# A change to a kernel

A Trainium2 kernel in raw Bass. Each change is traced through the code before it is run; then its result is given, and at the end why.

## The inputs

From the reference program:

~~~python
kernel_name = 'mk_perceiver_d1_seqx_r4_8da7d9'
~~~

The reference program's inputs, by name, type and shape:

~~~text
x: float32 [2, 256, 512]
ctx_512: float32 [2, 4096, 128]
L0_xattn_Wq: float32 [2048, 512]
L0_xattn_w_kc_q: float32 [16, 128, 384]
L0_xattn_w_kc_kv: float32 [16, 128, 128]
L0_xattn_W_qr: float32 [16, 384, 64]
L0_xattn_W_kr: float32 [16, 128, 64]
L0_xattn_Wo: float32 [512, 2048]
L0_attn_Wq: float32 [512, 512]
L0_attn_Wk: float32 [512, 512]
L0_attn_Wv: float32 [512, 512]
L0_attn_Wo: float32 [512, 512]
L0_ffn_wq_gate: int32 [1408, 512]
L0_ffn_s_gate: float32 [1408]
L0_ffn_wq_up: int32 [1408, 512]
L0_ffn_s_up: float32 [1408]
L0_ffn_wq_down: int32 [512, 1408]
L0_ffn_s_down: float32 [512]
~~~

## The kernel

This version passes the check below. Parts that the changes do not touch are left out, as marked.

~~~python
from contextlib import ExitStack
import numpy as np
import concourse.bass as bass
from concourse import mybir
# ... lines 5 to 10 stand in the diff
AX_X = mybir.AxisListType.X
P = 128
B, S, D = 2, 256, 512
NT = B * S // P
DC = D // P
H = 16
L = 4096
DCQ, R = 384, 64
QC = DCQ // P
CHUNK = 1024
NCH = L // CHUNK
HALF = 512
LB = L // P
TPH = S // P
NSTEP = NCH * TPH
PIECE = 512
NP = L // PIECE
HID = 1408
HC = HID // P
DK = D // H
# ... lines 31 to 34 left out
EXP_BITS = 0x7F800000
EXP_ONE = 1 << 23
# ... lines 37 to 42 stand in the diff
        def sem(name):
            return stack.enter_context(nc.semaphore(name))
        def sb(st, name, shape, dt=F32):
            return st.enter_context(nc.sbuf_tensor(name, shape, dt))
        ps_s = stack.enter_context(nc.psum_tensor("ps_s", [P, 4, HALF], F32))
        ps_t = stack.enter_context(nc.psum_tensor("ps_t", [P, 2, HALF], F32))
        ps_o = stack.enter_context(nc.psum_tensor("ps_o", [P, 2, HALF], F32))
        ident = sb(stack, "ident", [P, P])
        with ExitStack() as st:
            wgu_raw = sb(st, "wgu_raw", [P, HC * 2 * DC * P], I32)
        with ExitStack() as st:
            wgu = sb(st, "wgu", [P, HC * 2 * DC * P], F32R)
        arena = sb(stack, "arena", [P, 2 * H * B * S])
        qctx = arena[:, 0:H * B * S]
        wo_abs = arena[:, H * B * S:2 * H * B * S]
        with ExitStack() as st:
# ... lines 59 to 64 stand in the diff
        rstd = sb(stack, "rstd", [P, NT])
# ... lines 66 to 88 stand in the diff
                wq_hi = sb(st, "wq_hi", [P, 2, DC, P], F32R)
                wkcq_s = sb(st, "wkcq_s", [P, 2, DCQ])
                wqr_s = sb(st, "wqr_s", [P, 2, 2, QC, R])
                wkr_s = sb(st, "wkr_s", [P, 2, P])
                wkckv_s = sb(st, "wkckv_s", [P, 2, P])
                wot_s = sb(st, "wot_s", [P, 2, D])
                cosq = sb(st, "cosq", [P, QC, S])
# ... lines 96 to 110 stand in the diff
                nmax = sb(st, "nmax", [P, 2, NCH])
                nrow = sb(st, "nrow", [P, 2, 1])
                rsum = sb(st, "rsum", [P, 2, NCH])
                alpha = sb(st, "alpha", [P, 2, NCH])
                weigh = sb(st, "weigh", [P, 2, NCH])
                junk = sb(st, "junk", [P, 2, NCH])
                pair_sum = sb(st, "pair_sum", [P, 2])
                lsum = sb(st, "lsum", [P, 2, 1])
# ... lines 119 to 126 stand in the diff
            wdn_raw = sb(st, "wdn_raw", [P, HC, D], I32)
        with ExitStack() as st:
            wdn = sb(st, "wdn", [P, HC, D], F32R)
            yn = sb(st, "yn", [P, 2, D])
            nT_hi = sb(st, "nT_hi", [P, DC, TPH, P], F32R)
            nT_lo = sb(st, "nT_lo", [P, DC, TPH, P], F32R)
# ... lines 133 to 136 left out
            vtok = sb(st, "vtok", [P, TPH, NG, DK])
            same = sb(st, "same", [P, TPH, 4, P])
            gact = ctxT[:, 0:4, :].rearrange("p (i a) s -> p i (a s)", i=2)
            hid = ctxT[:, 4:8, :].rearrange("p (i a) s -> p i (a s)", i=2)
            dsc = ctxT[:, 8:12, :].rearrange("p a s -> p (a s)")
# ... lines 142 to 148 stand in the diff
        x_again = sem("x_again")
# ... lines 150 to 156 left out
        const_ok = sem("const_ok")
# ... lines 158 to 171 left out
        c_done = sem("c_done")
        qhk_ok = sem("qhk_ok")
        qr_ok = sem("qr_ok")
        d_ok = sem("d_ok")
        qabs_ok = sem("qabs_ok")
# ... lines 177 to 188 stand in the diff
        m_done = sem("m_done")
        exp_done = sem("exp_done")
# ... lines 191 to 193 left out
        pv_done = sem("pv_done")
# ... lines 195 to 197 left out
        weigh_ok = sem("weigh_ok")
        pair_ok = sem("pair_ok")
        o_used = sem("o_used")
# ... lines 201 to 206 stand in the diff
        wgu_in = [sem(f"wgu_in{j}") for j in range(HC)]
# ... lines 208 to 231 left out
        block = stack.enter_context(nc.Block())
        x_v = x.rearrange("b (u p) d -> p (b u) d", p=P)
        out_v = out.rearrange("b (u p) d -> p (b u) d", p=P)
# ... lines 235 to 243 stand in the diff
            return p_both[:, n % RING, 1, :]
        def bank(item):
            i = TAIL.index(item) % BANKS
            return ps_s[:, i, :] if i < 4 else ps_t[:, i - 4, :] if i < 6 else ps_o[:, 0, :]
# ... lines 248 to 258 left out
        KN_DONE = B * NP
        NCHUNK = NQT * NCH
        T0 = 4 * H
        @block.sync
        def _(sp):
# ... lines 264 to 300 left out
            for h in range(H - 2):
                refill(h, h % 2)
                if h < NP - 2:
                    sp.wait_ge(krope, 4 * (h + 1))
                    load_turn(h + 2, h % 2)
                if h >= 4 and h % 2 == 0:
                    sp.wait_ge(c_done, h - 2)
                    load_rotated(h // 2)
            sp.wait_ge(c_done, H - 4)
            load_rotated(H // 2 - 1)
            def turn_exponents(n):
                if n >= TURNED:
                    sp.wait_ge(pv_done, n - TURNED + 1)
                sp.wait_ge(lo_done, n + 1)
# ... lines 315 to 330 stand in the diff
            sp.dma_start(sdn, s_dn.partition_broadcast(P)).then_inc(wdn_in, 16)
            n = 2 * DC * P
            for j in range(HC):
                sp.dma_start(wgu_raw[:, j * n:(j + 1) * n], w_gu[:, j * n:(j + 1) * n])\
                  .then_inc(wgu_in[j], 16)
            for t in range(NT):
                sp.wait_ge(y_ok, t + 1)
                sp.dma_start(out_v[:, t, :], xres[:, t, :]).then_inc(y_out, 16)
            sp.wait_ge(y_out, 16 * NT)
        @block.gpsimd
        def _(pool):
# ... lines 342 to 348 stand in the diff
            pool.wait_ge(period_ok, 1)
# ... lines 350 to 352 left out
            def inverse_root(t0, n, done):
                pool.wait_ge(var_ok, done)
# ... lines 355 to 363 left out
            def kv_rope(p, i, k):
# ... lines 365 to 369 left out
                for a in range(2):
                    nc.gpsimd.tensor_tensor(rot[:, :, :, a, :], halves[:, :, :, 1 - a, :],
                                            sn[:, :, a, :].unsqueeze(1).to_broadcast([P, B, PIECE // P, P // 2]),
                                            ALU.mult).then_inc(krope, 1)
                pool.drain()
                nc.gpsimd.tensor_tensor(kv, kv, cs_k[:, i, 0, :].unsqueeze(1).to_broadcast([P, B, PIECE]),
                                        ALU.mult).then_inc(krope, 1)
                pool.drain()
                nc.gpsimd.tensor_tensor(kv, kv, krot[:, :, :], ALU.add).then_inc(krope, 1)
                pool.drain()
            with pool.Fori(0, NP // 2) as pair:
                for q in range(4):
# ... lines 382 to 409 stand in the diff
                nc.gpsimd.tensor_tensor(junk[:, i, :], alpha[:, i, :], rsum[:, i, :], ALU.mult).then_inc(row_ok, 1)
                pool.wait_ge(row_ok, 3 * t + 1)
                nc.gpsimd.tensor_tensor(pair_sum[:, :], junk[:, i, 0:2], junk[:, i, 2:4], ALU.add).then_inc(pair_ok, 1)
                pool.wait_ge(pair_ok, t + 1)
                nc.gpsimd.tensor_scalar(lsum[:, i, :], pair_sum[:, 0:1], pair_sum[:, 1:2], PSCALE, ALU.add,
                                        ALU.mult).then_inc(row_ok, 1)
# ... lines 416 to 418 left out
                nc.gpsimd.tensor_scalar(weigh[:, i, :], alpha[:, i, :], lrec[:, i, :], kunscale,
                                        ALU.mult, ALU.mult).then_inc(weigh_ok, 1)
            def sum_chunks(t):
                i = t % 2
                pool.wait_ge(o_used, t + 1)
                nc.gpsimd.tensor_tensor(osum[:, :, :], oscl[:, i, 0:2, :], oscl[:, i, 2:4, :],
                                        ALU.add).then_inc(ctx_half, 1)
                pool.drain()
# ... lines 427 to 442 stand in the diff
                    sum_chunks(t - 1)
                chunk_weights(t)
                if t % 2 and t // 2 < NP:
                    split_keys(1, t // 2)
            norm_root(("x", 0))
            sum_chunks(NQT - 1)
# ... lines 449 to 451 left out
        def _(act):
            act.wait_ge(x_in, 16)
            for q in range(4):
                cols = slice(q * L // 4, (q + 1) * L // 4)
                act.dma_start(kvr[:, :, cols], kv_v[:, :, cols]).then_inc(kv_in[q], 16)
            act.wait_ge(const_ok, 3)
            for c in range(DC):
                act.wait_ge(xnT_mm, c + 1)
                nc.scalar.copy(xnT_hi[:, c, :], ps_s[:, c, :]).then_inc(xnTh_ok, 1)
            act.wait_ge(mask_mm, 1)
            nc.scalar.copy(mask[:, :], ps_o[:, 0, 0:P]).then_inc(mask_ok, 1)
            def round_wq(i, k):
                act.wait_ge(wq_in[i], 16 * k)
                nc.scalar.copy(wq_hi[:, i, :, :], wq_s[:, i, :, :]).then_inc(wqh_ok, 1)
            def take_qhk(h, i):
                act.wait_ge(a_done, h + 1)
                nc.scalar.copy(qhk[:, i, :], ps_t[:, 0, :]).then_inc(qhk_ok, 1)
            def take_d(h):
                act.wait_ge(d_done, h + 1)
# ... lines 471 to 483 stand in the diff
            take_qhk(1, 1)
# ... lines 485 to 487 left out
            take_d(1)
# ... lines 489 to 513 stand in the diff
                act.wait_ge(exp_done, n + 1)
                nc.scalar.mul(p_hi(n), prob[:, n % 2, :], PSCALE).then_inc(hi_done, 1)
            def exponents(n):
                act.wait_ge(m_done, n + 1)
# ... lines 518 to 543 stand in the diff
                before = [FULL[m] for m in NORMS[:k] if m[1] % 2 == t % 2]
                if before:
                    act.wait_ge(full, max(before))
                nc.scalar.activation(yn[:, t % 2, :], xres[:, t, :], ACT.Identity, bias=nmr[:, t:t + 1],
                                     scale=rstd[:, t:t + 1]).then_inc(yn_ok, 1)
            def take(item, dst):
                act.wait_ge(full, FULL[item])
                nc.scalar.copy(dst, bank(item)).then_inc(act_free, 1)
# ... lines 552 to 554 left out
            def heads(name, p, n, dst):
# ... lines 556 to 566 left out
            def split_mix(m):
                act.wait_ge(wmix_in, 16 * 4)
                cols = slice(m * DC * D, (m + 1) * DC * D)
# ... lines 570 to 582 left out
            def shift_gu(j):
                n = 2 * DC * P
                act.wait_ge(wgu_in[j], 16)
                cols = slice(j * n, (j + 1) * n)
                nc.scalar.activation(wgu[:, cols], wgu_raw[:, cols], ACT.Copy, bias=-ZERO_POINT, scale=1.0).then_inc(wgu_ok, 1)
            def shift_down(k):
# ... lines 589 to 592 left out
                cols = slice(k * n, (k + 1) * n)
                nc.scalar.activation(w[:, cols], raw[:, cols], ACT.Copy, bias=-ZERO_POINT, scale=1.0).then_inc(wdn_ok, 1)
            def silu_gate(p, j):
# ... lines 596 to 599 left out
                nc.scalar.activation(gact[:, n % 2, :], bank(("gu", p, j))[:, 0:S], ACT.Silu,
                                     scale=sgu[:, j, 0:1]).then_inc(gact_ok, 1)
# ... lines 602 to 664 left out
        def _(dve):
# ... lines 666 to 710 left out
            for p in range(NP):
# ... lines 712 to 714 left out
            dve.wait_ge(kmax_ok, NP)
            nc.vector.tensor_reduce(kmax[:, NP:NP + 1], kmax[:, 0:NP], AX_X, ALU.max).then_inc(kmax_ok, 1)
# ... lines 717 to 742 stand in the diff
                                               in1=p_hi(n), op0=ALU.mult, op1=ALU.subtract).then_inc(lo_done, 1)
            def chunk_maximum(n):
                dve.wait_ge(s_done, n + 1)
# ... lines 746 to 772 stand in the diff
                dve.wait_ge(x_again, 16)
                if kind == "x":
                    dve.wait_ge(out_full, t + 1)
                    nc.vector.tensor_tensor(xres[:, t, :], ps_o[:, 1, :], xres[:, t, :], ALU.add).then_inc(out_free, 1)
                    dve.wait_ge(out_free, t + 1)
                else:
                    dve.wait_ge(full, FULL["mo", t])
                    nc.vector.tensor_tensor(xres[:, t, :], bank(("mo", t)), xres[:, t, :],
                                            ALU.add).then_inc(dve_free, 1)
                    dve.wait_ge(dve_free, FREE["mo", t])
                nc.vector.bn_stats(stats[:, t, :], xres[:, t, :]).then_inc(st_ln, 1)
                dve.wait_ge(st_ln, 2 * NT + 2 * k + 1)
# ... lines 785 to 804 stand in the diff
                    for a in range(4):
                        last = nc.vector.tensor_copy(by_head(kT, n, a, u), of_head(("k", p, n), a, u))
                last.then_inc(dve_free, 1)
            def half_values(p, n):
                dve.wait_ge(full, FULL["v", p, n])
                for u in range(TPH):
# ... lines 811 to 820 left out
            def mix_low(m):
                dve.wait_ge(wmixh_ok, m + 1)
                cols = slice(m * DC * D, (m + 1) * DC * D)
# ... lines 824 to 844 left out
            def hidden_low(p, j):
                n = HC * p + j
                dve.wait_ge(hh_ok, n + 1)
                cols = slice(j * S, (j + 1) * S)
# ... lines 849 to 908 left out
            finish(2)
# ... lines 910 to 916 stand in the diff
            for c in range(DC):
                for t in range(NT):
                    last = nc.tensor.transpose(ps_s[:, c, t * P:(t + 1) * P], xn[:, t, c * P:(c + 1) * P], ident[:, :])
                last.then_inc(xnT_mm, 1)
            pe.wait_ge(xnT_ok, DC)
            def q_head(h, i, first=False):
                pe.wait_ge(wq_ok, h + 1)
                if not first:
                    pe.wait_ge(qhk_ok, h)
# ... lines 926 to 940 left out
            def value_weights(h):
                pe.wait_ge(wrest_in[h % 2], 32 * (h // 2 + 1))
                if h:
                    pe.wait_ge(d_ok, h)
                nc.tensor.matmul(ps_o[:, 1, :], wkckv_s[:, h % 2, :], wot_s[:, h % 2, :],
                                 start=True, stop=True).then_inc(d_done, 1)
            def q_rotated(p):
                pe.wait_ge(wqr_in[p % 2], 32 * (p // 2 + 1))
# ... lines 949 to 955 stand in the diff
                                                qcos[:, (2 * p + i) % 3, c, :], start=(c == 0), stop=(c == QC - 1))
                last.then_inc(r_done, 1)
            def q_absorbed(p):
                pe.wait_ge(qr_ok, p + 1)
                if p:
# ... lines 961 to 970 stand in the diff
            value_weights(0)
# ... lines 972 to 974 left out
            for p in range(H // 2 - 1):
                q_wide(2 * p + 2, 0, p + 2)
# ... lines 977 to 1038 stand in the diff
                    pe.wait_ge(o_used, t - 1)
                if n < NCH:
                    pe.wait_ge(kn_done, 2 * (n + 1))
                elif n == NCHUNK // B:
                    pe.wait_ge(kn_done, KN_DONE)
# ... lines 1044 to 1070 stand in the diff
                    before = TAIL[k - BANKS]
                    pe.wait_ge(act_free if before[0] in ACT_TAKES or before[:2] in ACT_TAKES else dve_free, FREE[before])
                elif k == 6:
                    pe.wait_ge(o_used, NQT)
                else:
                    pe.wait_ge(exp_done, NCHUNK)
# ... lines 1077 to 1105 left out
            def mix_in(p, names):
                pe.wait_ge(dve_free, FREE["x", 2 * p + 1])
                for name in names:
                    m = "qkv".index(name)
                    pe.wait_ge(wmixl_ok, m + 1)
                    for n in range(2):
                        o = empty((name, p, n))
                        for i in range(2):
                            for c in range(DC):
                                w = (m * DC + c) * D + (2 * n + i) * P
                                cols = o[:, i * S:(i + 1) * S]
                                hi = nT_hi[:, c, :, :].rearrange("p u s -> p (u s)")
                                lo = nT_lo[:, c, :, :].rearrange("p u s -> p (u s)")
# ... lines 1119 to 1230 left out
            for j in range(HC):
# ... lines 1232 to 1240 stand in the diff
    return [(name, p, n) for name in names for n in range(2)]
def _pair(name, p, *j):
    return [(name, 2 * p + u, *j) for u in range(TPH)]
# ... lines 1244 to 1324 left out
~~~

## The check

Each version is built for the chip and then run in the instruction-level simulator with its race detector on. The run must end, and the outputs must be finite and agree with the reference within bounds. A version can fail by a data race, a semaphore race, a deadlock, NaN or inf, wrong values, a read of memory that it has not written, or a refusal by the build. The simulator fills memory that was never written with NaN and refuses most reads of bytes that still belong to an earlier tile. The race detector takes semaphore waits and drains, with what follows from them, as order. Queue order serves between TensorE's matmuls and transposes, except in the row-tile case below; on another engine it does not order a compute instruction's write after an earlier compute instruction's read, whatever the distance. It also counts as data races, when nothing orders them, two engines on one PSUM bank and 32-partition quadrant, reads included; two matmuls from different row tiles of one tiling mode into one bank and quadrant; and two Pool instructions in which different Q7 cores both read or both write the same 16 partitions, the cores being counted from each operand's start partition. A wait on an engine's compute instruction covers its earlier compute instructions. Most reads of SBUF or PSUM bytes last written under another tensor's name are refused, padding included.

## Change 1, to the kernel above

~~~diff
--- before.py
+++ after.py
@@ -5,6 +5,7 @@
 F32 = mybir.dt.float32
 F32R = mybir.dt.float32r
 F16 = mybir.dt.float16
+BF16 = mybir.dt.bfloat16
 I32 = mybir.dt.int32
 ALU = mybir.AluOpType
 ACT = mybir.ActivationFunctionType
@@ -37,6 +38,7 @@
 AHEAD = 5
 RING = 3
 TURNED = 4
+SOON = 12
 def build(nc, x, ctx_kv, wq_t, w_kcq, w_qr, w_kr, w_kckv, wo_t, cos_q, sin_q, cos_k, sin_k,
           w_mix, w_gu, w_dn, s_gu, s_dn, out):
     with ExitStack() as stack:
@@ -59,6 +61,8 @@
             hT = sb(st, "hT", [P, 2, HC * S], F32R)
         with ExitStack() as st:
             wmix_lo = sb(st, "wmix_lo", [P, 3 * DC * D], F32R)
+        with ExitStack() as st:
+            kn = sb(st, "kn", [P, B, NP, 2, PIECE], F16)
         kvr = sb(stack, "kvr", [P, B, L])
         stats = sb(stack, "stats", [P, NT, 6])
         mv = sb(stack, "mv", [P, NT, 2])
@@ -66,23 +70,29 @@
         mhalf = sb(stack, "mhalf", [P, NT])
         minus = sb(stack, "minus", [P, 1])
         mask = sb(stack, "mask", [P, P])
-        kmax = sb(stack, "kmax", [P, NP + 2])
-        kexp = sb(stack, "kexp", [P, 4], I32)
-        kscale = kexp[:, 2:3].bitcast(F32)
-        kunscale = kexp[:, 3:4].bitcast(F32)
         nmr = sb(stack, "nmr", [P, NT])
         with ExitStack() as keys:
-            kn0_hi = sb(keys, "kn0_hi", [P, L], F16)
-            kn0_lo = sb(keys, "kn0_lo", [P, L], F16)
+            kt0 = sb(keys, "kt0", [P, NP, 2, PIECE], F16)
             kn_raw = sb(keys, "kn_raw", [P, PIECE])
             period = kn_raw[:, 0:P]
+            ones = sb(keys, "ones", [P, P])
+            kmax = sb(keys, "kmax", [P, NP + 1])
+            qsum = sb(keys, "qsum", [P, H])
+            bound = sb(keys, "bound", [P, 1 + H])
+            power = sb(keys, "power", [P, 4, 1 + H], I32)
+            kscale = power[:, 2, 0:1].bitcast(F32)
+            kunscale = power[:, 3, 0:1].bitcast(F32)
+            unscale = sb(keys, "unscale", [P, H])
+            against = sb(keys, "against", [P, H])
+            with ExitStack() as once:
+                x_in1 = sb(once, "x_in1", [P, NT, D])
             with ExitStack() as st:
-                with ExitStack() as once:
-                    x_in1 = sb(once, "x_in1", [P, NT, D])
                 xnT_hi = sb(st, "xnT_hi", [P, DC, B * S], F32R)
+                xnT_lo = sb(st, "xnT_lo", [P, DC, B * S], F32R)
+            kt1 = sb(keys, "kt1", [P, NP, 2, PIECE], F16)
+            with ExitStack() as st:
                 cs_k = sb(st, "cs_k", [P, 2, 2, PIECE])
                 krot = sb(st, "krot", [P, B, PIECE])
-                xnT_lo = sb(st, "xnT_lo", [P, DC, B * S], F32R)
                 with ExitStack() as once:
                     wq_s = sb(once, "wq_s", [P, 2, DC, P])
                 wq_lo = sb(st, "wq_lo", [P, 2, DC, P], F32R)
@@ -96,15 +106,15 @@
                 sinq = sb(st, "sinq", [P, QC, S])
                 qhk = sb(st, "qhk", [P, 2, B * S])
                 qr_s = sb(st, "qr_s", [P, B * S])
+                q_size = sb(st, "q_size", [P, B * S], BF16)
                 qcos = sb(st, "qcos", [P, 3, QC, B * S])
                 qrot = sb(st, "qrot", [P, 2, QC, B * S])
                 xn = qcos[:, :, :, :].rearrange("p i c s -> p (i c s)")[:, 0:NT * D]\
                     .rearrange("p (t d) -> p t d", d=D)
             with ExitStack() as st:
-                kt_hi = sb(st, "kt_hi", [P, L], F32R)
-                kt_lo = sb(st, "kt_lo", [P, L], F32R)
-                q_hi = sb(st, "q_hi", [P, 2, P], F32R)
-                q_lo = sb(st, "q_lo", [P, 2, P], F32R)
+                q_raw = sb(st, "q_raw", [P, P])
+                q_hi = sb(st, "q_hi", [P, 2, P], F16)
+                q_lo = sb(st, "q_lo", [P, 2, P], F16)
                 prob = sb(st, "prob", [P, 2, CHUNK])
                 p_both = sb(st, "p_both", [P, RING, 2, CHUNK], F16)
                 pt_both = sb(st, "pt_both", [P, TURNED, 2, CHUNK // P, P], F16)
@@ -119,8 +129,7 @@
                 lrec = sb(st, "lrec", [P, 2, 1])
                 oscl = sb(st, "oscl", [P, 2, NCH, P])
                 osum = sb(st, "osum", [P, 2, P])
-                kn1_hi = sb(st, "kn1_hi", [P, L], F16)
-                kn1_lo = sb(st, "kn1_lo", [P, L], F16)
+                sized = sb(st, "sized", [P, 2, CHUNK], BF16)
         xres = sb(stack, "xres", [P, NT, D])
         ctxT = sb(stack, "ctxT", [P, H, P])
         with ExitStack() as st:
@@ -142,7 +151,7 @@
             sdn = ctxT[:, 12:16, :].rearrange("p a s -> p (a s)")
             sgu = sb(st, "sgu", [P, HC, 2])
             mixT = sb(st, "mixT", [P, 2 * DC, P])
-        kn_hi, kn_lo = (kn0_hi, kn1_hi), (kn0_lo, kn1_lo)
+        kt = (kt0, kt1)
         wmix = kvr[:, :, :].rearrange("p b c -> p (b c)")
         hT_hi, hT_lo = hT[:, 0, :], hT[:, 1, :]
         x_in = sem("x_in")
@@ -177,12 +186,13 @@
         rope_mul = sem("rope_mul")
         qrope_ok = sem("qrope_ok")
         kmax_ok = sem("kmax_ok")
-        kmax_all = sem("kmax_all")
-        kexp_ok = sem("kexp_ok")
+        qsum_ok = sem("qsum_ok")
+        bound_mm = sem("bound_mm")
+        bound_ok = sem("bound_ok")
+        power_ok = sem("power_ok")
         krope = sem("krope")
-        ktt_done = sem("ktt_done")
-        kth_done = sem("kth_done")
-        kt_done = sem("kt_done")
+        kt_in = [sem(f"kt_in{c}") for c in range(NCH)]
+        kt_next = sem("kt_next")
         knh_done = sem("knh_done")
         kn_done = sem("kn_done")
         s_done = sem("s_done")
@@ -201,6 +211,7 @@
         ctx_half = sem("ctx_half")
         ctx_done = sem("ctx_done")
         qh_done = sem("qh_done")
+        q_scaled = sem("q_scaled")
         q_ready = sem("q_ready")
         wmix_in = sem("wmix_in")
         wdn_in = sem("wdn_in")
@@ -235,9 +246,12 @@
         kv_v = ctx_kv.rearrange("b (p c) d -> p b (c d)", c=LB)
         NQT = B * H * TPH
         def slot(k):
-            return ps_s[:, 2 * (k % RING):2 * (k % RING) + 2, :] if k % RING < 2 else ps_t[:, :, :]
+            i = k % RING
+            return ps_t[:, :, :] if i == 0 else ps_s[:, 2 * i - 2:2 * i, :]
         def flat(banks):
             return banks.rearrange("p a c -> p (a c)")
+        def head_of(n):
+            return n // (NCH * TPH) % H
         def p_hi(n):
             return p_both[:, n % RING, 0, :]
         def p_lo(n):
@@ -315,16 +329,21 @@
                 sp.dma_start(pt_both[:, n % TURNED].rearrange("p a c q -> p (a c) q"),
                              p_both[:, n % RING].rearrange("p a c -> p (a c)"),
                              transpose=True).then_inc(pt_in[n % TURNED], 16)
+            def turn_keys(b, p, done):
+                sp.wait_ge(kn_done, b * NP + p + 1)
+                sp.dma_start(kt[b][:, p].rearrange("d a (c l) -> d (a c) l", l=P),
+                             kn[:, b, p].rearrange("l a k -> l (a k)"), transpose=True).then_inc(done, 16)
+            for p in range(NP):
+                turn_keys(0, p, kt_in[p // 2])
             for n in range(NCHUNK):
-                if n == NCHUNK // B:
-                    sp.wait_ge(kt_done, 8 * B)
-                    sp.wait_ge(kn_done, KN_DONE)
                 turn_exponents(n)
+                if n % 8 == 6 and 1 <= n // 8 <= NP:
+                    turn_keys(1, n // 8 - 1, kt_next)
+            sp.wait_ge(pv_done, NCHUNK)
             for m in range(4):
                 cols = slice(m * DC * D, (m + 1) * DC * D)
                 sp.dma_start(wmix[:, cols], w_mix[:, cols]).then_inc(wmix_in, 16)
             sp.wait_ge(ctx_done, NQT)
-            sp.wait_ge(pv_done, NCHUNK)
             sp.dma_start(wdn_raw[:, :, :].rearrange("p c n -> p (c n)"), w_dn).then_inc(wdn_in, 16)
             sp.dma_start(sgu[:, :, :].rearrange("p c n -> p (c n)"), s_gu).then_inc(wdn_in, 16)
             sp.wait_ge(out_full, NT)
@@ -342,7 +361,8 @@
             nc.gpsimd.memset(ident[:, :], 0.0).then_inc(const_ok, 1)
             nc.gpsimd.memset(mhalf[:, :], -0.5).then_inc(const_ok, 1)
             nc.gpsimd.memset(minus[:, :], -1.0).then_inc(const_ok, 1)
-            pool.wait_ge(const_ok, 3)
+            nc.gpsimd.memset(ones[:, :], 1.0).then_inc(const_ok, 1)
+            pool.wait_ge(const_ok, 4)
             nc.gpsimd.affine_select(out=ident[:, :], in_=ident[:, :], compare_op=ALU.not_equal, fill=1.0,
                                     base=0, pattern=[[-1, P]], channel_multiplier=1).then_inc(const_ok, 1)
             nc.gpsimd.memset(period, 0.0).then_inc(period_ok, 1)
@@ -382,28 +402,28 @@
                     pool.wait_ge(kv_in[q], 16)
                 kv_rope(2 * pair, 0, pair + 1)
                 kv_rope(2 * pair + 1, 1, pair + 1)
-            pool.wait_ge(kmax_ok, NP + 1)
-            nc.gpsimd.partition_all_reduce(kmax[:, NP + 1:NP + 2], kmax[:, NP:NP + 1], P,
-                                           bass.bass_isa.ReduceOp.max).then_inc(kmax_all, 1)
             def split_keys(b, p):
-                cols = bass.ds(p * PIECE, PIECE)
+                cols = slice(p * PIECE, (p + 1) * PIECE)
                 nc.gpsimd.tensor_tensor(kn_raw[:, :], kvr[:, b, cols], kscale.to_broadcast([P, PIECE]),
                                         ALU.mult).then_inc(knh_done, 1)
                 pool.drain()
-                nc.gpsimd.tensor_copy(kn_hi[b][:, cols], kn_raw[:, :]).then_inc(knh_done, 1)
+                nc.gpsimd.tensor_copy(kn[:, b, p, 0, :], kn_raw[:, :]).then_inc(knh_done, 1)
                 pool.drain()
-                nc.gpsimd.tensor_tensor(kn_lo[b][:, cols], kn_raw[:, :], kn_hi[b][:, cols],
+                nc.gpsimd.tensor_tensor(kn[:, b, p, 1, :], kn_raw[:, :], kn[:, b, p, 0, :],
                                         ALU.subtract).then_inc(kn_done, 1)
                 pool.drain()
             def split_query(t):
-                i = t % 2
+                i, h = t % 2, t // TPH % H
+                nc.gpsimd.tensor_tensor(q_raw[:, :], qctx[:, t * P:(t + 1) * P],
+                                        power[:, 2, 1 + h:2 + h].bitcast(F32).to_broadcast([P, P]),
+                                        ALU.mult).then_inc(q_scaled, 1)
+                pool.drain()
                 if t >= 2:
                     pool.wait_ge(s_done, NCH * (t - 1))
-                q = qctx[:, t * P:(t + 1) * P]
-                nc.gpsimd.tensor_copy(q_hi[:, i, :], q).then_inc(qh_done, 1)
+                nc.gpsimd.tensor_copy(q_hi[:, i, :], q_raw[:, :]).then_inc(qh_done, 1)
                 pool.drain()
-                nc.gpsimd.tensor_tensor(q_lo[:, i, :], q, q_hi[:, i, :].bitcast(F32),
-                                        ALU.subtract).then_inc(q_ready, 1)
+                nc.gpsimd.tensor_tensor(q_lo[:, i, :], q_raw[:, :], q_hi[:, i, :], ALU.subtract).then_inc(q_ready, 1)
+                pool.drain()
             def chunk_weights(t):
                 i = t % 2
                 pool.wait_ge(al_done, t + 1)
@@ -427,16 +447,18 @@
                 nc.gpsimd.tensor_tensor(qctx[:, t * P:(t + 1) * P], osum[:, 0, :], osum[:, 1, :],
                                         ALU.add).then_inc(ctx_done, 1)
                 pool.wait_ge(ctx_done, t + 1)
-            pool.wait_ge(kexp_ok, 4)
+            pool.wait_ge(power_ok, 4)
             pool.wait_ge(mask_mm, 1)
-            with pool.Fori(0, NP) as p:
+            for p in range(NP):
                 split_keys(0, p)
+            pool.wait_ge(power_ok, 4 + 6)
             pool.wait_ge(d_done, H)
             split_query(0)
             split_query(1)
-            pool.wait_ge(c_done, H)
-            pool.wait_ge(qabs_ok, H)
             for t in range(NQT):
+                if t == NCH:
+                    pool.wait_ge(power_ok, 4 + 6 + 6)
+                    pool.wait_ge(qabs_ok, H)
                 if t + 2 < NQT:
                     split_query(t + 2)
                 if t:
@@ -471,13 +493,26 @@
                 nc.scalar.copy(wo_abs[:, h * D:(h + 1) * D], ps_o[:, 1, :]).then_inc(d_ok, 1)
             def take_qr(p):
                 act.wait_ge(r_done, p + 1)
-                nc.scalar.copy(qr_s[:, :], ps_s[:, 3, :] if p == H // 2 - 1 else ps_t[:, 1, :]).then_inc(qr_ok, 1)
+                nc.scalar.copy(qr_s[:, :], ps_o[:, 0, :] if p == H // 2 - 1 else ps_t[:, 1, :]).then_inc(qr_ok, 1)
             def take_qabs(p):
                 act.wait_ge(c_done, 2 * p + 2)
                 for h in (2 * p, 2 * p + 1):
-                    src = ps_o[:, 0, :] if h % 2 == 0 else ps_o[:, 1, :] if h == H - 1 else ps_s[:, 3, :]
+                    last = p == H // 2 - 1
+                    src = ps_o[:, 1 if last else 0, :] if h % 2 == 0 else ps_o[:, 0, :] if last else ps_s[:, 3, :]
                     dst = qctx.rearrange("p (b c) -> p b c", b=B)[:, :, h * S:(h + 1) * S]
                     nc.scalar.copy(dst, src.rearrange("p (b s) -> p b s", b=B)).then_inc(qabs_ok, 1)
+            def size_queries(p):
+                act.wait_ge(qabs_ok, 2 * p + 2)
+                for h in (2 * p, 2 * p + 1):
+                    if h:
+                        act.wait_ge(qsum_ok, h)
+                    src = qctx.rearrange("p (b c) -> p b c", b=B)[:, :, h * S:(h + 1) * S]
+                    nc.scalar.activation(q_size[:, :].rearrange("p (b s) -> p b s", b=B), src, ACT.Abs,
+                                         accum_out=qsum[:, h:h + 1]).then_inc(qsum_ok, 1)
+            def take_bound(k, c0, c1):
+                act.wait_ge(bound_mm, k + 1)
+                src = ps_o[:, 0 if k < 2 else 1, 0:c1 - c0]
+                nc.scalar.copy(bound[:, c0:c1], src).then_inc(bound_ok, 1)
             round_wq(0, 1)
             round_wq(1, 1)
             take_qhk(0, 0)
@@ -489,25 +524,20 @@
             for p in range(H // 2 - 1):
                 round_wq(1, p + 2)
                 take_qhk(2 * p + 3, 1)
+                if p:
+                    size_queries(p - 1)
                 take_d(2 * p + 2)
                 take_qr(p)
+                if p == 4:
+                    take_bound(0, 0, 1)
+                if p == 6:
+                    take_bound(1, 1, 1 + SOON)
                 if 2 * p + 4 < H:
                     round_wq(0, p + 3)
                     take_qhk(2 * p + 4, 0)
                 take_d(2 * p + 3)
                 take_qabs(p)
-            def key_columns(b, g):
-                act.wait_ge(ktt_done, 8 * b + g + 1)
-                nc.scalar.copy(kt_hi[:, g * HALF:(g + 1) * HALF], ps_t[:, g % 2, :]).then_inc(kth_done, 1)
-            act.wait_ge(krope, 4 * NP)
-            for g in range(4):
-                key_columns(0, g)
-            take_qr(H // 2 - 1)
-            key_columns(0, 4)
-            key_columns(0, 5)
-            take_qabs(H // 2 - 1)
-            key_columns(0, 6)
-            key_columns(0, 7)
+            size_queries(H // 2 - 2)
             def take_hi(n):
                 if n >= RING:
                     act.wait_ge(pt_in[(n - RING) % TURNED], 16 * ((n - RING) // TURNED + 1))
@@ -518,26 +548,41 @@
                 if n >= 2:
                     act.wait_ge(lo_done, n - 1)
                 i, c = n // NCH % 2, n % NCH
-                scored = flat(slot(RING_AT["chunk", n]))
-                nc.scalar.activation(prob[:, n % 2, :], scored, ACT.Exp, bias=nmax[:, i, c:c + 1], scale=1.0,
-                                     accum_out=rsum[:, i, c:c + 1]).then_inc(exp_done, 1)
-            def next_keys(c):
-                act.wait_ge(ktt_done, 8 + c + 1)
-                nc.scalar.copy(kt_hi[:, c * CHUNK:(c + 1) * CHUNK], flat(slot(RING_AT["keys", c]))).then_inc(kth_done, 1)
+                h = head_of(n)
+                nc.scalar.activation(prob[:, n % 2, :], flat(slot(n)), ACT.Exp, bias=nmax[:, i, c:c + 1],
+                                     scale=unscale[:, h:h + 1], accum_out=rsum[:, i, c:c + 1]).then_inc(exp_done, 1)
             def weights_of_chunks(t):
                 act.wait_ge(nrow_done, t + 1)
                 nc.scalar.activation(alpha[:, t % 2, :], nmax[:, t % 2, :], ACT.Exp, bias=nrow[:, t % 2, :],
                                      scale=-1.0).then_inc(al_done, 1)
+            def weigh_chunks(t):
+                i = t % 2
+                act.wait_ge(weigh_ok, t + 1)
+                act.wait_ge(pv_done, NCH * (t + 1))
+                if t >= 2:
+                    act.wait_ge(ctx_done, t - 1)
+                for c in range(NCH):
+                    last = nc.scalar.mul(oscl[:, i, c, :], ps_o[:, i, c * P:(c + 1) * P], weigh[:, i, c:c + 1])
+                last.then_inc(o_used, 1)
             for n in range(NCHUNK):
                 if n == NCHUNK // B + NCH:
                     act.wait_ge(pv_done, NCHUNK // B)
                     act.dma_start(xres[:, :, :], x_v).then_inc(x_again, 16)
                 exponents(n)
                 take_hi(n)
-                if ("keys", n - NCHUNK // B + NCH) in RING_AT:
-                    next_keys(n - NCHUNK // B + NCH)
+                if n == 0:
+                    take_qr(H // 2 - 1)
+                if n == 1:
+                    take_qabs(H // 2 - 1)
+                if n == 2:
+                    size_queries(H // 2 - 1)
+                if n == 5:
+                    take_bound(2, 1 + SOON, 1 + H)
                 if n % NCH == NCH - 1:
                     weights_of_chunks(n // NCH)
+                    if n > NCH:
+                        weigh_chunks(n // NCH - 1)
+            weigh_chunks(NQT - 1)
             def normalise(norm):
                 k, t = NORMS.index(norm), norm[1]
                 act.wait_ge(nmr_ok, k + 1)
@@ -717,26 +762,32 @@
             for h in range(NP + 2, NP + 4):
                 wq_low(h, h % 2)
                 q_rope(h - 1)
-            dve.wait_ge(kmax_all, 1)
-            nc.vector.tensor_scalar(kexp[:, 0:1], kmax[:, NP + 1:NP + 2].bitcast(I32), EXP_BITS, None,
-                                    ALU.bitwise_and).then_inc(kexp_ok, 1)
-            dve.wait_ge(kexp_ok, 1)
-            nc.vector.tensor_scalar(kexp[:, 1:2], kexp[:, 0:1], float(15 * EXP_ONE), -1.0, ALU.max,
-                                    ALU.mult).then_inc(kexp_ok, 1)
-            dve.wait_ge(kexp_ok, 2)
-            nc.vector.tensor_scalar(kexp[:, 2:3], kexp[:, 1:2], float(268 * EXP_ONE), None,
-                                    ALU.add).then_inc(kexp_ok, 1)
-            nc.vector.tensor_scalar(kexp[:, 3:4], kexp[:, 1:2], -1.0, -float(14 * EXP_ONE), ALU.mult,
-                                    ALU.add).then_inc(kexp_ok, 1)
+            def powers(k, c0, c1, done):
+                dve.wait_ge(bound_ok, k + 1)
+                nc.vector.tensor_scalar(power[:, 0, c0:c1], bound[:, c0:c1].bitcast(I32), EXP_BITS, None,
+                                        ALU.bitwise_and).then_inc(power_ok, 1)
+                dve.wait_ge(power_ok, done + 1)
+                nc.vector.tensor_scalar(power[:, 1, c0:c1], power[:, 0, c0:c1], float(15 * EXP_ONE), -1.0, ALU.max,
+                                        ALU.mult).then_inc(power_ok, 1)
+                dve.wait_ge(power_ok, done + 2)
+                nc.vector.tensor_scalar(power[:, 2, c0:c1], power[:, 1, c0:c1], float(268 * EXP_ONE), None,
+                                        ALU.add).then_inc(power_ok, 1)
+                nc.vector.tensor_scalar(power[:, 3, c0:c1], power[:, 1, c0:c1], -1.0, -float(14 * EXP_ONE), ALU.mult,
+                                        ALU.add).then_inc(power_ok, 1)
+            def back_to_scores(k, c0, c1, done):
+                powers(k, c0, c1, done)
+                dve.wait_ge(power_ok, done + 4)
+                heads = slice(c0 - 1, c1 - 1)
+                nc.vector.tensor_scalar(unscale[:, heads], power[:, 3, c0:c1].bitcast(F32), kunscale, None,
+                                        ALU.mult).then_inc(power_ok, 1)
+                dve.wait_ge(power_ok, done + 5)
+                nc.vector.tensor_scalar(against[:, heads], unscale[:, heads], -1.0, None, ALU.mult).then_inc(power_ok, 1)
+            powers(0, 0, 1, 0)
             for h in range(NP + 4, H):
                 wq_low(h, h % 2)
                 q_rope(h - 1)
+            back_to_scores(1, 1, 1 + SOON, 4)
             q_rope(H - 1)
-            def key_columns(b, g):
-                dve.wait_ge(kth_done, 8 * b + g + 1)
-                cols = slice(g * HALF, (g + 1) * HALF)
-                nc.vector.tensor_tensor(kt_lo[:, cols], ps_t[:, g % 2, :], kt_hi[:, cols].bitcast(F32),
-                                        ALU.subtract).then_inc(kt_done, 1)
             def take_lo(n):
                 dve.wait_ge(hi_done, n + 1)
                 nc.vector.scalar_tensor_tensor(out=p_lo(n), in0=prob[:, n % 2, :], scalar=PSCALE,
@@ -746,27 +797,16 @@
                 i, c = n // NCH % 2, n % NCH
                 if c == 0 and n >= 2 * NCH:
                     dve.wait_ge(weigh_ok, n // NCH - 1)
-                nc.vector.tensor_reduce(nmax[:, i, c:c + 1], flat(slot(RING_AT["chunk", n])), AX_X, ALU.max,
-                                        negate=True).then_inc(m_done, 1)
+                h = head_of(n)
+                if n >= 2:
+                    dve.wait_ge(m_done, n - 1)
+                nc.vector.tensor_scalar(sized[:, n % 2, :], flat(slot(n)), against[:, h:h + 1], None, ALU.mult, ALU.min,
+                                        accum_out=nmax[:, i, c:c + 1]).then_inc(m_done, 1)
             def row_maximum(t):
                 dve.wait_ge(m_done, NCH * (t + 1))
                 if t >= 2:
                     dve.wait_ge(al_done, t - 1)
                 nc.vector.tensor_reduce(nrow[:, t % 2, :], nmax[:, t % 2, :], AX_X, ALU.min).then_inc(nrow_done, 1)
-            def next_keys(c):
-                dve.wait_ge(kth_done, 8 + c + 1)
-                cols = slice(c * CHUNK, (c + 1) * CHUNK)
-                nc.vector.tensor_tensor(kt_lo[:, cols], flat(slot(RING_AT["keys", c])), kt_hi[:, cols].bitcast(F32),
-                                        ALU.subtract).then_inc(kt_done, 2)
-            def weigh_chunks(t):
-                i = t % 2
-                dve.wait_ge(weigh_ok, t + 1)
-                dve.wait_ge(pv_done, NCH * (t + 1))
-                if t >= 2:
-                    dve.wait_ge(ctx_done, t - 1)
-                nc.vector.tensor_tensor(oscl[:, i, :, :], ps_o[:, i, :].rearrange("p (c d) -> p c d", c=NCH),
-                                        weigh[:, i, :].unsqueeze(2).to_broadcast([P, NCH, P]),
-                                        ALU.mult).then_inc(o_used, 1)
             def layer_norm(norm):
                 k = NORMS.index(norm)
                 kind, t = norm
@@ -785,20 +825,15 @@
                 nc.vector.bn_aggr(mv[:, t, :], stats[:, t, :]).then_inc(st_ln, 1)
                 dve.wait_ge(st_ln, 2 * NT + 2 * k + 2)
                 nc.vector.tensor_scalar(mv[:, t, 1:2], mv[:, t, 1:2], EPS, None, ALU.add).then_inc(var_ok, 1)
-            for g in range(8):
-                key_columns(0, g)
             chunk_maximum(0)
             for n in range(NCHUNK):
-                if n % NCH == NCH - 1 and n > NCH:
-                    weigh_chunks(n // NCH - 1)
                 if n + 1 < NCHUNK:
                     chunk_maximum(n + 1)
                 take_lo(n)
                 if n % NCH == NCH - 2:
                     row_maximum(n // NCH)
-                if ("keys", n - NCHUNK // B + NCH) in RING_AT:
-                    next_keys(n - NCHUNK // B + NCH)
-            weigh_chunks(NQT - 1)
+                if n == 8:
+                    back_to_scores(2, 1 + SOON, 1 + H, 10)
             def keys_of_heads(p, n):
                 dve.wait_ge(full, FULL["k", p, n])
                 for u in range(TPH):
@@ -910,7 +945,7 @@
             finish(3)
         @block.tensor
         def _(pe):
-            pe.wait_ge(const_ok, 4)
+            pe.wait_ge(const_ok, 5)
             pe.wait_ge(period_ok, 2)
             nc.tensor.matmul(ps_o[:, 0, 0:P], period, period, start=True, stop=True).then_inc(mask_mm, 1)
             pe.wait_ge(xn_ok, NT)
@@ -949,7 +984,10 @@
                 pe.wait_ge(qrope_ok, 2 * p + 2)
                 if p:
                     pe.wait_ge(qr_ok, p)
-                o = ps_s[:, 3, :] if p == H // 2 - 1 else ps_t[:, 1, :]
+                last_pair = p == H // 2 - 1
+                if last_pair:
+                    pe.wait_ge(qabs_ok, 2 * p)
+                o = ps_o[:, 0, :] if last_pair else ps_t[:, 1, :]
                 for c in range(QC):
                     for i in range(2):
                         last = nc.tensor.matmul(o[i * R:(i + 1) * R, :], wqr_s[:, p % 2, i, c, :],
@@ -961,10 +999,17 @@
                     pe.wait_ge(qabs_ok, 2 * p)
                 else:
                     pe.wait_ge(mask_ok, 1)
+                last_pair = p == H // 2 - 1
+                if last_pair:
+                    pe.wait_ge(d_ok, H)
+                if p in (4, 6):
+                    pe.wait_ge(bound_ok, 1 if p == 4 else 2)
                 for i in range(2):
-                    o = ps_o[:, 0, :] if i == 0 else ps_o[:, 1, :] if p == H // 2 - 1 else ps_s[:, 3, :]
+                    o = ps_o[:, 1 if last_pair else 0, :] if i == 0 else ps_o[:, 0, :] if last_pair else ps_s[:, 3, :]
                     rows = slice(i * R, (i + 1) * R)
                     nc.tensor.matmul(o, wkr_s[rows, p % 2, :], qr_s[rows, :], start=True, stop=True).then_inc(c_done, 1)
+            def add_up(o, parts):
+                nc.tensor.matmul(o, ones[:, :], parts, start=True, stop=True).then_inc(bound_mm, 1)
             q_head(0, 0, True)
             q_wide(0, 0, 1, True)
             q_head(1, 1)
@@ -977,62 +1022,43 @@
                 q_head(2 * p + 3, 1)
                 value_weights(2 * p + 2)
                 q_rotated(p)
+                if p == 4:
+                    pe.wait_ge(qabs_ok, 2 * p)
+                    pe.wait_ge(kmax_ok, NP + 1)
+                    add_up(ps_o[:, 0, 0:1], kmax[:, NP:NP + 1])
+                if p == 6:
+                    pe.wait_ge(qsum_ok, SOON)
+                    add_up(ps_o[:, 0, 0:SOON], qsum[:, 0:SOON])
                 q_wide(2 * p + 3, 1, p + 2)
                 if 2 * p + 4 < H:
                     q_head(2 * p + 4, 0)
                 value_weights(2 * p + 3)
                 q_absorbed(p)
-            def key_columns(b, g):
-                for k in range(4):
-                    blk = 4 * g + k
-                    last = nc.tensor.transpose(ps_t[:, g % 2, k * P:(k + 1) * P],
-                                               kvr[:, b, blk * P:(blk + 1) * P], ident[:, :])
-                last.then_inc(ktt_done, 1)
-            pe.wait_ge(krope, 4 * NP)
-            pe.wait_ge(qhk_ok, H)
-            pe.wait_ge(qr_ok, H // 2 - 1)
-            for g in range(4):
-                if g >= 2:
-                    pe.wait_ge(kt_done, g - 1)
-                key_columns(0, g)
-            q_rotated(H // 2 - 1)
-            for g in range(4, 6):
-                pe.wait_ge(kt_done, g - 1)
-                key_columns(0, g)
-            pe.wait_ge(d_ok, H)
-            q_absorbed(H // 2 - 1)
-            for g in range(6, 8):
-                pe.wait_ge(kt_done, g - 1)
-                key_columns(0, g)
             def free_slot(k):
                 if k >= RING:
-                    kind, n = RING_ORDER[k - RING]
-                    if kind == "chunk":
-                        pe.wait_ge(exp_done, n + 1)
-                    else:
-                        pe.wait_ge(kt_done, 8 + 2 * (n + 1))
+                    pe.wait_ge(exp_done, k - RING + 1)
+                elif k == 0:
+                    pe.wait_ge(qhk_ok, H)
+                    pe.wait_ge(qr_ok, H // 2 - 1)
+                else:
+                    pe.wait_ge(rope_mul, H)
+                    pe.wait_ge(qabs_ok, H - 2)
             def scores(n):
-                k, t, c = RING_AT["chunk", n], n // NCH, n % NCH
-                free_slot(k)
+                b, t, c = n // (NCHUNK // B), n // NCH, n % NCH
+                free_slot(n)
                 if c == 0:
                     pe.wait_ge(q_ready, t + 1)
-                if t % (NQT // B) == 0:
-                    pe.wait_ge(kt_done, 8 * (t // (NQT // B)) + 2 * (c + 1))
+                if t == 0:
+                    pe.wait_ge(kt_in[c], 16 * 2)
+                elif n == NCHUNK // B:
+                    pe.wait_ge(kt_next, 16 * NP)
                 for a in range(2):
-                    o = slot(k)[:, a, :]
-                    cols = slice(c * CHUNK + a * HALF, c * CHUNK + (a + 1) * HALF)
-                    nc.tensor.matmul(o, q_hi[:, t % 2, :], kt_hi[:, cols], start=True, stop=False)
-                    nc.tensor.matmul(o, q_hi[:, t % 2, :], kt_lo[:, cols], start=False, stop=False)
-                    last = nc.tensor.matmul(o, q_lo[:, t % 2, :], kt_hi[:, cols], start=False, stop=True)
+                    o = slot(n)[:, a, :]
+                    hi, lo = kt[b][:, 2 * c + a, 0, :], kt[b][:, 2 * c + a, 1, :]
+                    nc.tensor.matmul(o, q_hi[:, t % 2, :], hi, start=True, stop=False)
+                    nc.tensor.matmul(o, q_hi[:, t % 2, :], lo, start=False, stop=False)
+                    last = nc.tensor.matmul(o, q_lo[:, t % 2, :], hi, start=False, stop=True)
                 last.then_inc(s_done, 1)
-            def next_keys(c):
-                k = RING_AT["keys", c]
-                free_slot(k)
-                for j in range(CHUNK // P):
-                    blk = c * (CHUNK // P) + j
-                    last = nc.tensor.transpose(slot(k)[:, j // 4, j % 4 * P:(j % 4 + 1) * P],
-                                               kvr[:, 1, blk * P:(blk + 1) * P], ident[:, :])
-                last.then_inc(ktt_done, 1)
             def weighed_keys(n):
                 b, t, c = n // (NCHUNK // B), n // NCH, n % NCH
                 if c == 0 and t >= 2:
@@ -1044,27 +1070,33 @@
                 o = ps_o[:, t % 2, c * P:(c + 1) * P]
                 pe.wait_ge(pt_in[n % TURNED], 16 * (n // TURNED + 1))
                 pt_hi, pt_lo = pt_both[:, n % TURNED, 0], pt_both[:, n % TURNED, 1]
+                per = PIECE // P
                 for k in range(CHUNK // P):
-                    keys = slice((c * (CHUNK // P) + k) * P, (c * (CHUNK // P) + k + 1) * P)
-                    nc.tensor.matmul(o, pt_hi[:, k, :], kn_hi[b][:, keys], start=(k == 0), stop=False)
-                    nc.tensor.matmul(o, pt_hi[:, k, :], kn_lo[b][:, keys], start=False, stop=False)
+                    p, keys = 2 * c + k // per, slice(k % per * P, (k % per + 1) * P)
+                    nc.tensor.matmul(o, pt_hi[:, k, :], kn[:, b, p, 0, keys], start=(k == 0), stop=False)
+                    nc.tensor.matmul(o, pt_hi[:, k, :], kn[:, b, p, 1, keys], start=False, stop=False)
                 for k in range(CHUNK // P):
-                    keys = slice((c * (CHUNK // P) + k) * P, (c * (CHUNK // P) + k + 1) * P)
-                    last = nc.tensor.matmul(o, pt_lo[:, k, :], kn_hi[b][:, keys], start=False,
+                    p, keys = 2 * c + k // per, slice(k % per * P, (k % per + 1) * P)
+                    last = nc.tensor.matmul(o, pt_lo[:, k, :], kn[:, b, p, 0, keys], start=False,
                                             stop=(k == CHUNK // P - 1))
                 last.then_inc(pv_done, 1)
-            pe.wait_ge(rope_mul, H)
-            pe.wait_ge(kt_done, 8)
-            for n in range(AHEAD):
-                scores(n)
+            scores(0)
+            scores(1)
+            scores(2)
+            q_rotated(H // 2 - 1)
+            scores(3)
+            q_absorbed(H // 2 - 1)
+            scores(4)
             pe.wait_ge(qabs_ok, H)
-            pe.wait_ge(d_ok, H)
             for n in range(NCHUNK):
                 if n + AHEAD < NCHUNK:
                     scores(n + AHEAD)
-                if ("keys", n + AHEAD - NCHUNK // B + NCH) in RING_AT:
-                    next_keys(n + AHEAD - NCHUNK // B + NCH)
+                if n == NCH:
+                    pe.wait_ge(bound_ok, 3)
                 weighed_keys(n)
+                if n == 1:
+                    pe.wait_ge(qsum_ok, H)
+                    add_up(ps_o[:, 1, 0:H - SOON], qsum[:, SOON:H])
             def empty(item):
                 k = TAIL.index(item)
                 if k >= BANKS:
@@ -1232,9 +1264,6 @@
                 gate_up(1, j)
             down(2)
             down(3)
-RING_ORDER = [item for n in range(B * H * TPH * NCH)
-              for item in [("chunk", n)] + ([("keys", n % NCH)] if n // NCH == H * TPH - 1 else [])]
-RING_AT = {item: k for k, item in enumerate(RING_ORDER)}
 def _columns(t):
     return [("ctx", t, g) for g in range(4)]
 def _mix_in(p, names):
~~~

### Trace

1. The diff in order.
- Constants: BF16 and SOON = 12 appear.
- SBUF: `kn` shares `kvr`'s base. `kt0`, `kt1`, `ones`, `qsum`, `bound`, `power`, `unscale`, `against` join the keys scope. `xnT_hi` and `xnT_lo` get a scope under `kt1`. `q_size` joins the setup scope, and `q_raw` and `sized` join the attention scope. `kt_hi`, `kt_lo` and `kn1_*` go.
- Semaphores: `kt_in[c]`, `kt_next`, `qsum_ok`, `bound_mm`, `bound_ok`, `power_ok`, `q_scaled` are new.
- PSUM: `slot(0)` becomes `ps_t`. The last pair uses `ps_o` banks 0 and 1.
- SP: `turn_keys` transposes `kn` into `kt`.
- Pool: `ones`, in-place key split, scaled fp16 queries.
- ACT: `size_queries`, `take_bound`, `weigh_chunks`. The last pair's copies move inside the chunk loop.
- DVE: `powers`, `back_to_scores`, `chunk_maximum` writing `sized`.
- PE: key transposes go, `add_up` comes, and `q_rotated(7)` and `q_absorbed(7)` move after `scores(2)` and `scores(3)`.

2. Does the build have space? Fixed: ident 512, arena 65536, kvr 32768, then stats 96, mv 32, rstd 16, mhalf 16, minus 4, mask 512, nmr 16, giving 99508. Keys: kt0 16384, kn_raw 2048, ones 512, small tensors 36+64+68+272+64+64 = 568, kt1 16384, giving 135404. Setup scope: cs_k 8192, krot 4096, wq_lo 4096, wq_hi 4096, wkcq_s 3072, wqr_s 3072, wkr_s 1024, wkckv_s 1024, wot_s 4096, cosq 3072, sinq 3072, qhk 4096, qr_s 2048, q_size 1024, qcos 18432, qrot 12288, which is 76800. The total is 212204. The Trainium skill's SBUF page gives about 208 KiB usable, 212992 bytes. Padding to 32 bytes adds about 150. It fits.

3. Is the in-place split of `kvr` into `kn` sound? Piece (b, p) of `kvr` covers bytes (8b+p)*2048 for 2048 bytes, and `kn[:, b, p]` covers the same range. `kn_raw` takes the product, a drain follows, then hi and lo are written from `kn_raw`. The next piece is untouched. `wmix` is written only after `sp.wait_ge(pv_done, NCHUNK)`.

4. Do the constants and `power_ok` agree? Pool increments `const_ok` four times and then once for the affine select, and PE waits for 5. `powers(0, 0, 1, 0)` gives 1 to 4. `back_to_scores(1, ..., 4)` gives 5 to 10 and the third 11 to 16. Pool waits 4, 10 and 16. Those counts match.

5. Is fp16 precision enough? The query bound is a sum over 65536 magnitudes, about 2^13 times the largest. Scaled queries lie near 1, and the low part goes down to steps of 2^-24. Keys are bounded by a sum of 128 maxima. Both splits keep about 22 bits, and `unscale` is the product of both inverse powers. No wrong value arises here.

6. Does the interleaved start hang? PE issues scores 0, 1, 2, then `q_rotated(7)`, which waits `qabs_ok` 14, given before the loop. `scores(3)` needs `exp_done` 1. `q_absorbed(7)` needs `qr_ok` 8, which ACT gives at n = 0. `qabs_ok` 16 comes at n = 1, `qsum_ok` 16 at n = 2. `add_up` at PE n = 1 waits for it while ACT n = 2 needs only score 2. `bound_ok` 3 comes at ACT n = 5, whose score was issued at PE n = 0. The chain advances.

7. PSUM around that start: `ps_o` bank 0 takes the rotated pair after `qabs_ok` 14, then head 15 after `qr_ok` 8. `weighed_keys(0)` follows `qabs_ok` 16. Bank 1 takes head 14 after `d_ok` 16. The bound in bank 1 is read before n = 4 by `pe.wait_ge(bound_ok, 3)`. The banks are ordered.

8. The SBUF side of the same move: the setup scope and the attention scope share one base, just after `kt1`. Are setup tensors still live while attention tensors are written? Offsets from that base, setup: wkcq_s 20480 to 23552, wqr_s to 26624, wkr_s to 27648, wkckv_s to 28672, wot_s to 32768, cosq to 35840, sinq to 38912, qhk to 43008, qr_s to 45056, q_size to 46080, qcos from 46080. Attention: q_raw, q_hi, q_lo end at 1536, prob at 9728, p_both at 22016, pt_both at 38400, the small ones near 38592, oscl 42688, osum 43712, `sized` 43712 to 47808. Padding shifts the end by under 100 bytes.

9. `sized[1]` therefore lies at 45760 to 47808. `qcos` slot 0 starts at 46080. `q_rotated(7)` reads slots `(2 * p + i) % 3`, that is 14 % 3 = 2 and 15 % 3 = 0. So PE reads slot 0 after issuing scores 2. DVE's `chunk_maximum(1)` waits `s_done` 2 only (`m_done` is its own from n = 2) and writes `sized[:, 1, :]`. `s_done` 2 is carried by `scores(1)`, which stands before `q_rotated(7)`, so it covers nothing of it. Nothing in the other direction orders the write before the read: `q_rotated` waits `wqr_in[1]` 128, `qrope_ok` 16, `qabs_ok` 14 and `qr_ok` 7, all older. The write and the read are unordered.

10. A second pair of the same kind: `pt_both` slot 0 is at 22016 to 26112, and `wqr_s[:, 1]` is at 25088 to 26624, read by the same matmuls. The DMA of `turn_exponents(0)` waits only `lo_done` 1, since n < TURNED. That follows exponent 0, not `q_rotated(7)`. Slots 1 and beyond cover `wkr_s`, read by `q_absorbed(7)`, with `lo_done` 2 as the only wait.

11. A third: `qr_s` at 43008 to 45056 meets `sized[0]`. ACT's `take_qr(7)` writes it after exponent 0, while DVE's `chunk_maximum(2)` writes `sized[0]` after `s_done` 3. No wait joins them. `q_size` likewise meets both halves of `sized` at ACT n = 2. Previously the scores began only after these pair-7 reads on PE, so the overlay was harmless.

12. Weighing. Counts, banks, precision and space hold. The overlay of `sized` and `pt_both` on `qcos`, `wqr_s` and `qr_s` is unordered on every schedule, met first around `q_rotated(7)`. Depending on timing the same bytes could be refused as another tensor's data, or give bad values, but the missing order is the certain part. The forecast is a data race.

Verdict before the run: it fails with a data race (chance of passing: 12 in 100).

### Result

The version failed with a data race.

~~~text
RaceCondition: Single-core race (core 0)
WRITE(sized) without proper synchronization with prior op WRITE(q_size) which is Activation instruction #94, but this WRITE is only synchronized with Activation instructions through #89.
Prior Instruction I-2833 : ACT Activation wait:S[qsum_ok]>=13 out=[dt.bfloat16@q_size_set:[[512, 128], [1, 512]], dt.float32@qsum_set+13:[[16, 128], [1, 1]]] in=[dt.float32@arena_set+3328:[[16384, 128], [4096, 2], [1, 256]], 0, 1, 0] func=ActivationFunctionType.Abs  update:S[qsum_ok]++1
Current Instruction I-5510 : DVE TensorScalarPtr wait:S[s_done]>=1 out=[dt.bfloat16@sized_set:[[2048, 128], [1, 1024]], dt.float32@nmax_set:[[8, 128], [1, 1]]] in=[dt.float32@ps_t_set:[[1024, 128], [1, 1024]], dt.float32@against_set:[[16, 128], [1, 1]]] op0=AluOpType.mult reverse0=False op1=AluOpType.min reverse1=False apply_transpose=False is_tensor_scalar_addr=False is_scalar_tensor_tensor=False is_tensor_tensor_scan=False negate_second_output=False  update:S[m_done]++1
~~~

## Trying a fix

Step 11 found the overlay of `q_size` under `sized`. The message names an earlier meeting: `size_queries(6)`, head 13 (`qsum_set+13`), against `chunk_maximum(0)`, which waits `s_done` 1. Moving every pair-7 tensor above the attention scope also cures steps 9 and 10.

~~~diff
--- before.py
+++ after.py
@@ -99,6 +99,4 @@
                 wq_hi = sb(st, "wq_hi", [P, 2, DC, P], F32R)
                 wkcq_s = sb(st, "wkcq_s", [P, 2, DCQ])
-                wqr_s = sb(st, "wqr_s", [P, 2, 2, QC, R])
-                wkr_s = sb(st, "wkr_s", [P, 2, P])
                 wkckv_s = sb(st, "wkckv_s", [P, 2, P])
                 wot_s = sb(st, "wot_s", [P, 2, D])
@@ -106,8 +104,10 @@
                 sinq = sb(st, "sinq", [P, QC, S])
                 qhk = sb(st, "qhk", [P, 2, B * S])
+                qrot = sb(st, "qrot", [P, 2, QC, B * S])
+                wqr_s = sb(st, "wqr_s", [P, 2, 2, QC, R])
+                wkr_s = sb(st, "wkr_s", [P, 2, P])
                 qr_s = sb(st, "qr_s", [P, B * S])
                 q_size = sb(st, "q_size", [P, B * S], BF16)
                 qcos = sb(st, "qcos", [P, 3, QC, B * S])
-                qrot = sb(st, "qrot", [P, 2, QC, B * S])
                 xn = qcos[:, :, :, :].rearrange("p i c s -> p (i c s)")[:, 0:NT * D]\
                     .rearrange("p (t d) -> p t d", d=D)
@@ -826,4 +826,5 @@
                 dve.wait_ge(st_ln, 2 * NT + 2 * k + 2)
                 nc.vector.tensor_scalar(mv[:, t, 1:2], mv[:, t, 1:2], EPS, None, ALU.add).then_inc(var_ok, 1)
+            dve.wait_ge(qrope_ok, H)
             chunk_maximum(0)
             for n in range(NCHUNK):
~~~

The five late tensors now start at 51200, above the attention end near 47904; the total stays the same. `sized` instead covers `qrot`, so DVE first waits `qrope_ok` 16, likely given by its own `q_rope(15)`. The other overlaid tensors are finished by PE before `scores(0)`. The risk is a fault in the long loop or the tail that this race hid; a pass is somewhat likelier than not. Chance of passing: 66 in 100.

The patched version passed the check.

The run confirms the new layout with the wait as one patch; it was not run on a chip. This cures the fault and keeps the change. "Moving every pair-7 tensor" is false: five tensors now lie above the attention scope, while `qrot`, which lay above it before the patch, comes under `sized`. "The other overlaid tensors are finished by PE" is false too: Pool's `kv_rope` uses `cs_k` and `krot`, and `scores(0)` follows that work through its wait for `q_ready` 1. The lines that read `cosq` and `sinq` are left out. The `qrope_ok` wait holds `chunk_maximum(0)` until the rotations end. That it is needed rests on the left-out body of `q_rope`; no run tested it alone.

## Why change 1 failed

The deciding rule is the stated check: only waits and drains order two engines' writes. Before the change `scores(0)` stood behind the last pair's work on PE, and `q_size` and `sized` did not exist. For the reported pair only the checker objects, since the printed code reads neither tensor. The overlays on `qcos`, `wqr_s` and `qr_s` could spoil values on a chip (not run).

The trace in hindsight. The forecast of a data race was right. Steps 8 to 11 decided it: the shared base and the overlay of `sized`.

Step 11, "`q_size` likewise meets both halves of `sized` at ACT n = 2", names a later meeting and misses the reported one: that write of `q_size` is issued before the chunk loop. Step 12 leaves `q_size` out, so its "met first around `q_rotated(7)`" is wrong for the first fault: the reported pair comes with `chunk_maximum(0)`, while `q_rotated(7)` stands after `scores(2)`. Step 10, "Slots 1 and beyond cover `wkr_s`", is too wide: of the slots from 1 on, only slot 1, at 26112 to 30208, meets `wkr_s` at 26624 to 27648; slots 2 and 3 start above it.

The byte sums in steps 2 and 8 recount correctly. Step 5's "about 2^13 times the largest" rested on a guess about the inputs. The first result confirms the `sized` and `q_size` overlay; the pairs with `qcos`, `wqr_s`, `wkr_s` and `qr_s` were not reported, and the patched version has none of them.

To carry over. When work of a setup scope is moved to overlap a later scope on the same base, lay out both scopes in bytes and check every late setup access, discarded outputs included, against every unordered access of each later tensor on the same bytes, where at least one of the two is a write. The first write is not enough: `take_qr(7)` follows `chunk_maximum(0)` and is still unordered with `chunk_maximum(2)`. Start with work issued just before the loop, not only with what was moved inside it.
